# A change to a kernel

A Trainium2 kernel in raw Bass. Each change is traced through the code before it is run; then its result is given, and at the end why.

## The inputs

From the reference program:

~~~python
kernel_name = 'mk_recurrent_d1_jaxref_r8_f075e5'
~~~

The reference program's inputs, by name, type and shape:

~~~text
L0_attn_x: float32 [2, 1024, 128]
L0_attn_W_in: float32 [384, 128]
L0_attn_conv_w: float32 [192, 4]
L0_attn_conv_b: float32 [192]
L0_attn_W_gates: float32 [384, 192]
L0_attn_b_gates: float32 [384]
L0_attn_forget_base: float32 [192]
L0_attn_W_out: float32 [128, 192]
L0_ffn_Wqkv: float32 [6, 128, 3072]
L0_ffn_q_scale: float32 [6, 64]
L0_ffn_k_scale: float32 [6, 64]
L0_ffn_Wo: float32 [6, 1024, 128]
L0_ffn_ln_g: float32 [6, 128]
L0_ffn_ln_b: float32 [6, 128]
L0_ffn_W1: float32 [6, 128, 682]
L0_ffn_b1: float32 [6, 682]
L0_ffn_W2: float32 [6, 341, 128]
L0_ffn_b2: float32 [6, 128]
~~~

## The kernel

This version passes the check below. Parts that the changes do not touch are left out, as marked.

~~~python
import math
from contextlib import ExitStack
from dataclasses import dataclass
import numpy as np
import concourse.bass as bass
from concourse import mybir
F32 = mybir.dt.float32
I32 = mybir.dt.int32
F32R = mybir.dt.float32r
BF16 = mybir.dt.bfloat16
ALU = mybir.AluOpType
ACT = mybir.ActivationFunctionType
AX = mybir.AxisListType
P = 128
B, SEQ, DIM = 2, 1024, 128
TILES = SEQ // P
HIDDEN, CONV_K = 192, 4
HID_LO, HID_HI = P, HIDDEN - P
DEPTH, HEADS, DH, WINDOW = 6, 16, 64, 32
INNER = HEADS * DH
HP = HEADS // 2
FF = int(DIM * 4 * 2 / 3)
FF_CHUNKS = [(c, min(P, FF - c)) for c in range(0, FF, P)]
QK_SCALE = 8.0
MASKED = -1e30
LN_EPS = 1e-5
NORM_FLOOR_SQ = 1e-24
STEPS = DEPTH * TILES
# ... lines 29 to 36 stand in the diff
class Step:
    l: object
    t: int
    @property
    def fixed(self):
        return isinstance(self.l, int)
    @property
    def n(self):
        return self.l * TILES + self.t
    @property
    def tile(self):
        return self.t % TILES
    @property
    def layer(self):
        return self.l + self.t // TILES
    @property
    def first(self):
        return self.fixed and self.n == 0
    @property
    def past_first_layer(self):
        return not self.fixed or self.n >= TILES
    @property
    def last_layer(self):
        return self.fixed and self.l == DEPTH - 1
    def __add__(self, k):
        return Step(self.l, self.t + k)
    def __sub__(self, k):
# ... lines 64 to 87 stand in the diff
    for b in range(B):
        if valid(i - 2):
            order += [("probs", b, f) for f in range(2)]
# ... lines 91 to 93 left out
def pv_order(i):
    order = []
# ... lines 96 to 110 left out
def build(nc, a):
    with ExitStack() as ctx:
        def sb(name, shape, dt=F32):
            return ctx.enter_context(nc.sbuf_tensor(name, shape, dt))
        def sem(name):
            return ctx.enter_context(nc.semaphore(name))
        x = sb("x", [P, B, 1 + SEQ])
        xmid = sb("xmid", [P, B, 1 + SEQ])
        branch = sb("branch", [P, B, SEQ])
        ident = sb("ident", [P, P])
        eps_col = sb("eps_col", [P, 1])
# ... lines 122 to 128 stand in the diff
@dataclass(frozen=True)
class RecurrentTiles:
    w_in: object
    par: object
# ... lines 133 to 138 stand in the diff
            return ctx.enter_context(nc.sbuf_tensor(name, shape, dt))
        def sem(name):
            return ctx.enter_context(nc.semaphore(name))
# ... lines 142 to 158 left out
        with nc.Block() as block:
            @block.sync
            def _(sp):
                xin = a["x"].rearrange("b (t p) d -> p (b t) d", p=P)
                for q in range(X_PARTS):
                    sp.dma_start(xt(q * PART, PART).rearrange('p (t d) -> p t d', d=DIM), xin[:, q * PART:(q + 1) * PART, :]).then_inc(s_x[q], 16)
                sp.dma_start(ident[:, :], a["ident"]).then_inc(s_const, 16)
                sp.dma_start(w.rot[:, :, :], a["rot"]).then_inc(w.consts, 16)
# ... lines 167 to 169 left out
            def _(pool):
                nc.gpsimd.memset(eps_col[:, :], LN_EPS).then_inc(s_set, 1)
                nc.gpsimd.memset(rec.one_col[:, 0:1], 1.0 + 1e-6).then_inc(s_set, 1)
# ... lines 173 to 178 stand in the diff
                    w.split_low(nc.gpsimd, pool, 0, part)
            @block.vector
            def _(dve):
# ... lines 182 to 189 left out
                v.tensor_scalar(ve[:, :], mv[:, :, 1], LN_EPS, None, ALU.add).then_inc(s_ve, 1)
# ... lines 191 to 227 left out
def layer_tiles(nc, ctx, a, xmid):
    def sb(name, shape, dt=F32):
        return ctx.enter_context(nc.sbuf_tensor(name, shape, dt))
    def sem(name):
        return ctx.enter_context(nc.semaphore(name))
# ... lines 233 to 235 left out
    w.w_raw = sb("w_raw", [P, 3 * INNER])
    w.w_hi, w.w_lo = sb("w_hi", [P, 3 * INNER], F32R), sb("w_lo", [P, 3 * INNER], F32R)
    w.qk = per_stream("qk", [P, 2 * INNER])
    w.tokens = w.qk[0][:, :].rearrange("p (t d) -> p t d", d=DIM)
# ... lines 240 to 246 left out
    w.rot = sb("rot", [P, TILES, 4 * DH])
# ... lines 248 to 257 left out
    w.wqkv_in, w.hi_ready, w.lo_ready = [[sem(f"w{n}_{what}") for n in "qkv"] for what in ("loaded", "high", "low")]
# ... lines 259 to 272 left out
        row = a["scales"][bass.ds(l * 4 * DH, 4 * DH)]
# ... lines 274 to 288 left out
        for part in range(3):
# ... lines 290 to 310 left out
def layers(nc, a, x, xmid, branch, ident, w, rec):
    with ExitStack() as ctx:
        def sb(name, shape, dt=F32):
            return ctx.enter_context(nc.sbuf_tensor(name, shape, dt))
        def sem(name):
            return ctx.enter_context(nc.semaphore(name))
        def per_stream(name, shape):
            return [sb(f"{name}{b}", shape) for b in range(B)]
        w_hi, w_lo, wo, w1, w2, ln_gb, b2, b1, rot, scales, centre_w, mean_col, ones, v_own, v_back, qbd, kT, pbd = (
# ... lines 320 to 324 left out
        qk = w.qk
        xsh = per_stream("xsh", [P, P])
        xs_hi, xs_lo = ([sb(f"xs_{n}{b}", [P, P], F32R) for b in range(B)] for n in ("hi", "lo"))
        sq = sb("sq", [P, 2 * INNER])
        ss, rinv = (per_stream(n, [P, 2 * HEADS + B]) for n in ("ss", "rinv"))
        newt, floored, lnv = (sb(n, [P, 2 * HEADS + B]) for n in ("newt", "floored", "log_ss"))
        t2 = sb("t2", [P, 2 * INNER])
        qkr = per_stream("qkr", [P, 2 * INNER])
        v_new = per_stream("v_new", [P, INNER])
# ... lines 334 to 338 left out
        ps_qn = [ctx.enter_context(nc.psum_tensor(f"ps_qn{i}", [P, COLS], F32)) for i in range(2)]
# ... lines 340 to 359 stand in the diff
        VAR = P + B * P
        consts, cleared, centre_ready, lo_ready, wo_in, gb_in, w1_in, w2_in, b2_in = (
            w.consts, w.cleared, w.centre_ready, w.lo_ready, w.wo_in, w.gb_in, w.w1_in, w.w2_in, w.b2_in)
        qn_full, qn_done = [[sem(f"qn_{n}{i}") for i in range(2)] for n in ("filled", "evacuated")]
        tr_full, tr_done = [[sem(f"tr_{n}{i}") for i in range(2)] for n in ("filled", "evacuated")]
        pv_full, pv_done = [[sem(f"pv_{n}{i}") for i in range(2)] for n in ("filled", "evacuated")]
        def streams(name):
            return [sem(f"{name}{b}") for b in range(B)]
        tab_ready, mask_in, mask_ready, fx_in = sem("tab_ready"), sem("mask_loaded"), sem("mask_ready"), sem("fx_shifted")
        x_shifted, xs_high, xs_ready = map(streams, ("x_shifted", "xs_high", "xs_ready"))
        squared, ss_sum, newton, logged, rooted, added, qk_ready = map(streams, (
            "squared", "ss_sum", "newton", "logged", "rooted", "added", "qk_ready"))
        v_carried, v_moved, k_carried = map(streams, ("v_carried", "v_moved", "k_carried"))
        s_full, s_read = sem("scores_filled"), sem("scores_read")
        max_ready, exp_ready, sum_ready, rec_ready, probs_ready = map(streams, (
            "max_ready", "exp_ready", "sum_ready", "rec_ready", "probs_ready"))
# ... lines 376 to 383 stand in the diff
        def after_first(eng, semaphore, value, step):
            if not step.first:
                eng.wait_ge(semaphore, value)
        def wait_fill(eng, sems, order, i, what):
            if exists(order, i, what):
                bank, n = fill(order, i, what)
                eng.wait_ge(sems[bank], n)
# ... lines 391 to 409 left out
        with nc.Block() as block:
            @block.sync
            def _(sp):
# ... lines 413 to 448 left out
                def load_weights(i, b):
# ... lines 450 to 465 left out
                    elif (i.t, b) == (3, 1):
                        wait_fill(sp, qn_full, qn_order, i, ("up", 2))
                        w.load_w1(sp, l)
                        wait_fill(sp, qn_done, qn_order, i, ("up", 2))
# ... lines 470 to 475 left out
                def load_recurrent(i, b):
# ... lines 477 to 490 stand in the diff
                def half(i, b):
# ... lines 492 to 494 left out
                    shift_x(*next_tile(i, b))
# ... lines 496 to 501 stand in the diff
                steps(sp, half)
            @block.tensor
            def _(pe):
                mm, tr = nc.tensor.matmul, nc.tensor.transpose
                def flat(t):
                    return t[:, :, :].rearrange("p b t -> p (b t)")
                def next_bank(i, what):
                    bank, n = fill(qn_order, i, what)
                    ring_free(pe, qn_done, bank, n)
                    return bank
                def qkv(i, b, chunks):
# ... lines 513 to 517 left out
                    for c in chunks:
                        bank = next_bank(i, ("qkv", b, c))
                        part = slice(c * COLS, (c + 1) * COLS)
# ... lines 521 to 631 left out
                def ffn_centre(i):
# ... lines 633 to 637 left out
                    mm(ps_qn[bank][:, 0:B * P], centre_w[:, :], flat(fx), start=True, stop=True).then_inc(qn_full[bank], 1)
                def ffn_up(i, c):
# ... lines 640 to 646 left out
                    bank = next_bank(i, ("up", c))
# ... lines 648 to 709 stand in the diff
                    probs_v(i, b, 1)
# ... lines 711 to 713 left out
                    qkv(i, b, (3,))
# ... lines 715 to 726 stand in the diff
                        qkv(i, b, (4,))
                        ffn_broadcast(i)
# ... lines 729 to 736 stand in the diff
                steps(pe, half)
            @block.scalar
            def _(act):
# ... lines 740 to 749 left out
                def evac_probs(i, b, k):
# ... lines 751 to 758 left out
                    for u in range(2):
                        rows = slice(DH * u, DH * (u + 1))
# ... lines 761 to 835 left out
                def ffn_gelu(i, c):
# ... lines 837 to 840 left out
                    act.wait_ge(qn_full[bank], k)
# ... lines 842 to 844 left out
                    f(hid[0:w, c, :, :].rearrange("p b t -> p (b t)"), ps_qn[bank][0:w, B * P:2 * B * P], ACT.Gelu,
                      bias=b1[0:w, len(FF_CHUNKS) + c:len(FF_CHUNKS) + c + 1], scale=1.0).then_inc(gel_ready, 1)
                def rec_bank(i, what):
# ... lines 848 to 940 stand in the diff
                    wait_fill(act, qn_full, qn_order, Step(l - 1, TILES - 1), ("qkv", 1, 2 * part + 1))
                    w.split_high(round_weights, act, l, part)
                def half(i, b):
                    new_layer = i.t == TILES - 1 and b == 1 and not i.last_layer
                    inverse_root(*norm_tile(i, b), i - 3)
                    evac_probs(i, b, 0)
# ... lines 947 to 953 stand in the diff
                    square(i, b, 2)
                    exps(*softmax_tile(i, b))
# ... lines 956 to 989 stand in the diff
                def rotate(i, b, c):
                    if not valid(i):
                        return
                    k, part = c // 2, slice(c * COLS, (c + 1) * COLS)
                    bank, n = fill(qn_order, i, ("qkv", b, c))
                    if c % 2 == 0:
                        if b:
                            dve.wait_ge(added[0], 2 * i.n + k + 1)
                        elif not i.first:
                            dve.wait_ge(added[1], 2 * i.n + k - 1)
# ... lines 1000 to 1102 left out
                def decay_rates():
                    n = 0
                    fb, tmp = rec.par[:, :, 7:8], soft_tmp
                    def link(ins):
                        nonlocal n
                        n += 1
                        ins.then_inc(softplus, 1)
                        dve.wait_ge(softplus, n)
                    dve.wait_ge(rec_par_in, 16)
                    link(v.tensor_scalar(tmp[0][:, :, :], fb, -1.0, None, ALU.mult))
                    link(v.tensor_tensor(tmp[0][:, :, :], tmp[0][:, :, :], fb, ALU.max))
                    link(v.tensor_scalar(rec.half_b[:, :, :], rec.par[:, :, 5:7], 0.5, None, ALU.mult))
                    dve.wait_ge(softplus_exp, 1)
                    e = tmp[1]
                    link(v.tensor_scalar(tmp[2][:, :, :], e[:, :, :], 2.0, None, ALU.add))
                    link(v.reciprocal(tmp[3][:, :, :], tmp[2][:, :, :]))
                    link(v.tensor_tensor(tmp[3][:, :, :], tmp[3][:, :, :], e[:, :, :], ALU.mult))
                    link(v.tensor_tensor(tmp[4][:, :, :], tmp[3][:, :, :], tmp[3][:, :, :], ALU.mult))
                    link(v.tensor_scalar(tmp[5][:, :, :], tmp[4][:, :, :], 1.0 / 17, 1.0 / 15, ALU.mult, ALU.add))
                    for k in (13, 11, 9, 7, 5, 3, 1):
                        link(v.tensor_tensor(tmp[5][:, :, :], tmp[5][:, :, :], tmp[4][:, :, :], ALU.mult))
                        link(v.tensor_scalar(tmp[5][:, :, :], tmp[5][:, :, :], 1.0 / k, None, ALU.add))
                    link(v.tensor_tensor(tmp[5][:, :, :], tmp[5][:, :, :], tmp[3][:, :, :], ALU.mult))
                    link(v.tensor_scalar(tmp[6][:, :, :], fb, 0.0, None, ALU.max))
                    link(v.tensor_scalar(tmp[5][:, :, :], tmp[5][:, :, :], 2.0, None, ALU.mult))
# ... lines 1128 to 1177 stand in the diff
                    less_max(*soft)
                    for c in range(4):
# ... lines 1180 to 1185 stand in the diff
                        evac_v(i, b, 4)
                        evac_v(i, b, 5)
                    else:
# ... lines 1189 to 1191 left out
                        square_sums(i, b)
# ... lines 1193 to 1201 stand in the diff
            @block.gpsimd
            def _(pool):
                g = nc.gpsimd
                def tables(i):
                    if not valid(i):
                        return
                    if not i.first:
                        for c in (2, 3):
                            wait_fill(pool, qn_done, qn_order, i - 1, ("qkv", 1, c))
# ... lines 1211 to 1214 left out
                def floor(s, b, n):
                    lo, hi = root_span(s, b, n)
# ... lines 1217 to 1272 left out
                def spread_roots(i):
# ... lines 1274 to 1279 left out
                    g.tensor_tensor(diag[:, :, :], ident[:, :].unsqueeze(1).broadcast_to([P, B, P]),
                                    rinv[0][:, 2 * HEADS:].unsqueeze(2).broadcast_to([P, B, P]),
                                    ALU.mult).then_inc(diag_ready, 1)
                def low_x(t, b):
                    if not valid(t):
                        return
# ... lines 1286 to 1304 stand in the diff
                    newton_step(s, other, i - 3)
                    scale(s, other, 1)
                    scale(s, other, 0)
# ... lines 1308 to 1320 left out
                        tables(i + 1)
# ... lines 1322 to 1328 stand in the diff
                g.tensor_copy(mask_bf[:, :, :], fc[:, :, :]).then_inc(mask_ready, 1)
                g.tensor_copy(sel_bf[:, :], fsq[:, 0, :]).then_inc(mask_ready, 1)
                tables(Step(0, 0))
                low_x(Step(0, 0), 0)
                steps(pool, half)
def combine(nc, a, x, branch, ident, w):
    with ExitStack() as ctx:
        def sem(name):
            return ctx.enter_context(nc.semaphore(name))
# ... lines 1338 to 1345 left out
        def quarter(t, q, lead=0):
# ... lines 1347 to 1386 left out
    half = np.arange(0, DH, 2, dtype=f)
# ... lines 1388 to 1392 left out
    scale = np.power(base[None, :], power[:, None]).astype(f)
# ... lines 1394 to 1412 left out
        for row in range(WINDOW):
            spread[:, odd, row, odd, :, row] = 1.0
    return m.reshape(P, 2, P), spread.reshape(P, P)
def kernel(L0_attn_x, L0_attn_W_in, L0_attn_conv_w, L0_attn_conv_b, L0_attn_W_gates, L0_attn_b_gates,
# ... lines 1417 to 1424 left out
    rec_par = np.stack([by_channel[0:HID_LO], np.concatenate([by_channel[HID_LO:], by_channel[HID_LO:]])], 1)
# ... lines 1426 to 1430 left out
    b1 = np.asarray(L0_ffn_b1)
    for c, (r, m) in enumerate(FF_CHUNKS):
        small[:, 0:m, SM_VAL + c] = b1[:, r:r + m]
# ... lines 1434 to 1440 stand in the diff
        "x": arr(L0_attn_x), "w_in_t": arr(np.asarray(L0_attn_W_in).T), "w_gates_t": arr(w_gates_t),
        "w_out_t": arr(np.asarray(L0_attn_W_out).T), "rec_par": arr(rec_par), "Wqkv": arr(L0_ffn_Wqkv), "Wo": arr(L0_ffn_Wo),
# ... lines 1443 to 1449 stand in the diff
    r = run_bass_kernel_spmd(nc, [{f"in_{n}": v for n, v in arrays.items()}], core_ids=[0])
    return r.results[0]["out"]
~~~

## The check

Each version is built for the chip and then run in the instruction-level simulator with its race detector on. The run must end, and the outputs must be finite and agree with the reference within bounds. A version can fail by a data race, a semaphore race, a deadlock, NaN or inf, wrong values, a read of memory that it has not written, or a refusal by the build. The simulator fills memory that was never written with NaN and refuses most reads of bytes that still belong to an earlier tile.

## Change 1, to the kernel above

~~~diff
--- before.py
+++ after.py
@@ -29,8 +29,7 @@
 LOOP = 6
 DRAIN = 5
 COLS = 512
-REC_TILES = 4
-TOK = SEQ // REC_TILES
+REC_START = 42
 SM_G, SM_B, SM_B2, SM_VAL, SM_GATE = 0, 1, 2, 3, 6
 SMALL = 9
 @dataclass(frozen=True)
@@ -64,24 +63,26 @@
         return Step(self.l, self.t - k)
 def valid(step):
     return not step.fixed or 0 <= step.n < STEPS
+HIDDEN_AT, CONV_AT, RATES_AT, SCAN_AT, GATE_AT, OUT_AT = 0, 1, 3, 4, 5, 6
 def rec_tile(i, b, stage):
-    half = 2 * (i.n - STEPS) + b - stage
-    return half // 2 if half % 2 == 0 and 0 <= half // 2 < REC_TILES else None
-HIDDEN_AT, GATES_AT, SCAN_AT, OUT_AT = range(4)
-def rec_fills(i, b, stage, names):
+    half = 2 * (i.n - REC_START) + b - stage
+    return half // 2 if half % 2 == 0 and 0 <= half // 2 < TILES else None
+def rec_step(k, stage):
+    return Step(0, REC_START + k + stage // 2)
+def rec_fills(i, b, stage, *names):
     k = rec_tile(i, b, stage)
-    return [] if k is None else [(name, k, n) for name in names for n in range(2)]
+    return [] if k is None else [(name, k) for name in names]
 def qn_order(i):
     order = []
     for b in range(B):
         new = valid(i)
         up = b == 1 and valid(i - 4)
-        order += rec_fills(i, b, HIDDEN_AT, ["hidden"]) + rec_fills(i, b, GATES_AT, ["gate"])
         order += [("qkv", b, c) for c in range(4)] * new
         order += ["centre"] * (b == 0 and valid(i - 3))
+        order += rec_fills(i, b, HIDDEN_AT, "hidden") + rec_fills(i, b, OUT_AT, "branch")
+        order += rec_fills(i, b, GATE_AT, "gate") + rec_fills(i, b, RATES_AT, "rates0", "rates1")
         order += [("up", 0), ("up", 1)] * up + [("qkv", b, 4)] * new + [("up", 2)] * up
         order += [("qkv", b, 5)] * new
-        order += rec_fills(i, b, GATES_AT, ["rates", "rates_hi"]) + rec_fills(i, b, OUT_AT, ["branch"])
     return order
 def tr_order(i):
     order = []
@@ -122,7 +123,8 @@
         s_const = sem("const_loaded")
         w = layer_tiles(nc, ctx, a, xmid)
         rec = RecurrentTiles(sb("rec_w_in", [P, 2 * HIDDEN]), sb("rec_par", [P, 2, 8]), sb("rec_half_b", [P, 2, 2]),
-                             sb("rec_c4", [P, 2, 1]), sb("rec_one", [P, 2]))
+                             sb("rec_c4", [P, 2, 1]), sb("rec_one", [P, 2]), sb("rec_w_rates", [P, 7 * P]), sb("rec_w_out", [P, 3, P]),
+                             sb("rec_hidden", [P, 3, CONV_K - 1 + P]))
         normalise(nc, a, x, xmid, ident, eps_col, s_const, w, rec)
         layers(nc, a, x, xmid, branch, ident, w, rec)
         combine(nc, a, x, branch, ident, w)
@@ -133,6 +135,9 @@
     half_b: object
     c4: object
     one_col: object
+    w_rates: object
+    w_out: object
+    hidden: object
 def normalise(nc, a, x, xmid, ident, eps_col, s_const, w, rec):
     with ExitStack() as ctx:
         def sb(name, shape, dt=F32):
@@ -173,6 +178,8 @@
                 nc.gpsimd.memset(rec.one_col[:, 1:2], -math.log(2.0)).then_inc(s_set, 1)
                 nc.gpsimd.memset(x[:, :, 0:1], 0.0).then_inc(s_set, 1)
                 w.clear(nc.gpsimd)
+                nc.gpsimd.memset(rec.w_out[:, :, :], 0.0)
+                nc.gpsimd.memset(rec.hidden[:, :, :], 0.0)
                 pool.wait_ge(s_const, 16)
                 for part in range(3):
                     w.split_high(nc.gpsimd.tensor_copy, pool, 0, part)
@@ -340,20 +347,15 @@
         ps_tr = [ctx.enter_context(nc.psum_tensor(f"ps_tr{i}", [P, COLS], F32)) for i in range(2)]
         ps_s = ctx.enter_context(nc.psum_tensor("ps_s", [P, HP, 2, 2 * WINDOW], F32))
         ps_pv = [ctx.enter_context(nc.psum_tensor(f"ps_pv{i}", [P, COLS], F32)) for i in range(2)]
-        late = rot[:, :, :].rearrange("p t d -> p (t d)")
-        gate = w.w_raw[:, :].rearrange("p (g t) -> p g t", g=3)
-        GATE_COLS = 2 * P + B * P
-        wg_lo, wg_hi = late[:, 0:GATE_COLS], late[:, GATE_COLS:2 * GATE_COLS]
-        wo_lo, wo_hi = late[:, 2 * GATE_COLS:2 * GATE_COLS + DIM], late[:, 2 * GATE_COLS + DIM:2 * GATE_COLS + 2 * DIM]
-        def groups(flat, at, width=TOK):
-            return flat[:, at:at + 3 * width].rearrange("p (g t) -> p g t", g=3)
-        LEAD = CONV_K - 1
+        w_low, w_high = rec.w_rates[:, 0:4 * P], rec.w_rates[:, 4 * P:7 * P]
+        LEAD, HIDDEN_COLS = CONV_K - 1, CONV_K - 1 + P
+        def rec_buffer(n):
+            return w.w_raw[:, n * 3 * P:(n + 1) * 3 * P].rearrange("p (g t) -> p g t", g=3)
         soft_tmp = [sb(f"softplus{i}", [P, 2, 1]) for i in range(7)]
-        hidden = [groups(t, 3 * TOK, LEAD + TOK) for t in (t2, qk[1])]
-        conv, decay, admit, drive = groups(qk[1], 0), groups(t2, 0), groups(sq, 0), groups(sq, 3 * TOK)
-        state = [groups(t, 0) for t in v_new]
+        hidden, conv, drive = rec.hidden, [rec_buffer(0), rec_buffer(1)], [rec_buffer(2), rec_buffer(3)]
+        decay, admit, gate = rec_buffer(4), rec_buffer(5), rec_buffer(6)
         def token_tile(k):
-            return slice(k * TOK, (k + 1) * TOK)
+            return slice(k * P, (k + 1) * P)
         def stream_rows(b):
             return slice(HID_HI * b, HID_HI * (b + 1))
         DOWN = slice(P, P + B * P)
@@ -376,8 +378,8 @@
         diag_ready, fxn_ready, gel_ready = map(sem, ("diag_ready", "fxn_ready", "gelu_ready"))
         branch_in, rec_w, rec_wg, rec_par_in = sem("xn_copied"), sem("rec_w_loaded"), sem("rec_gate_w_loaded"), sem("rec_par_loaded")
         softplus, softplus_exp = sem("softplus"), sem("softplus_exp")
-        rec_clear, rec_conv, rec_alpha, rec_var, rec_log, rec_beta, rec_admit, rec_drive, rec_h, rec_gate = map(sem, (
-            "rec_clear", "rec_conv", "rec_alpha", "rec_var", "rec_log", "rec_beta", "rec_admit", "rec_drive", "rec_h", "rec_gate"))
+        rec_conv, rec_alpha, rec_var, rec_log, rec_beta, rec_admit, rec_drive, rec_h, rec_gate = map(sem, (
+            "rec_conv", "rec_alpha", "rec_var", "rec_log", "rec_beta", "rec_admit", "rec_drive", "rec_h", "rec_gate"))
         NEWTON = 5
         def cols(step, lead):
             return slice(step.tile * P + lead, step.tile * P + lead + P)
@@ -477,14 +479,11 @@
                     if (i.n, b) == (1, 0):
                         sp.dma_start(branch[:, :, :], x[:, :, 1:]).then_inc(branch_in, 16)
                         sp.dma_start(rec.w_in[:, :], a["w_in_t"]).then_inc(rec_w, 16)
-                        sp.dma_start(rec.par[:, :, :], a["rec_par"]).then_inc(rec_par_in, 16)
-                    if (i.n, b) == (STEPS - 1, 1):
-                        sp.wait_ge(tab_ready, STEPS)
-                        sp.dma_start(wg_lo, a["w_gates_t"][0:HID_LO, :]).then_inc(rec_wg, 16)
-                        sp.dma_start(wo_lo, a["w_out_t"][0:HID_LO, :]).then_inc(rec_wg, 16)
+                        sp.dma_start(w_low, a["w_gates_t"][0:HID_LO, :]).then_inc(rec_wg, 16)
+                        sp.dma_start(rec.w_out[:, 0, :], a["w_out_t"][0:HID_LO, :]).then_inc(rec_wg, 16)
                         for s in range(B):
-                            sp.dma_start(wg_hi[stream_rows(s), :], a["w_gates_t"][HID_LO:HIDDEN, :]).then_inc(rec_wg, 16)
-                            sp.dma_start(wo_hi[stream_rows(s), :], a["w_out_t"][HID_LO:HIDDEN, :]).then_inc(rec_wg, 16)
+                            sp.dma_start(w_high[stream_rows(s), :], a["w_gates_t"][HID_LO:HIDDEN, s * P:(s + 3) * P]).then_inc(rec_wg, 16)
+                            sp.dma_start(rec.w_out[stream_rows(s), 1 + s, :], a["w_out_t"][HID_LO:HIDDEN, :]).then_inc(rec_wg, 16)
                     if (i.n, b) == (STEPS, 1):
                         sp.wait_ge(qk_ready[0], 2 * STEPS)
                         sp.dma_start(w.tokens[:, :, :], a["x"].rearrange("b (t p) d -> p (b t) d", p=P)).then_inc(w.tokens_in, 16)
@@ -496,6 +495,7 @@
                     carry_k(i, b)
                     move_v(i, b)
                     load_weights(i, b)
+                sp.dma_start(rec.par[:, :, :], a["rec_par"]).then_inc(rec_par_in, 16)
                 sp.dma_start(fc[:, :, :], a["mask"]).then_inc(mask_in, 16)
                 sp.dma_start(fsq[:, 0, :], a["sel"]).then_inc(mask_in, 16)
                 shift_x(Step(0, 0), 0)
@@ -648,62 +648,62 @@
                     mm(ps_qn[bank][0:w, 0:B * P], w1[:, r:r + w], flat(fxn), start=True, stop=True)
                     mm(ps_qn[bank][0:w, B * P:2 * B * P], w1[:, FF + r:FF + r + w], flat(fxn),
                        start=True, stop=True).then_inc(qn_full[bank], 1)
-                def rec_from_x(i, b, what, stage, c0):
-                    k = rec_tile(i, b, stage)
+                def rec_hidden(i, b):
+                    k = rec_tile(i, b, HIDDEN_AT)
                     if k is None:
                         return
-                    if (what, k) == ("hidden", 0):
+                    if k == 0:
                         pe.wait_ge(rec_w, 16)
                         pe.wait_ge(branch_in, 16)
-                    bank = next_bank(i, (what, k, 0))
-                    mm(ps_qn[bank][:, :].rearrange("p (b t) -> p b t", b=B), rec.w_in[:, c0:c0 + HID_LO], branch[:, :, token_tile(k)],
-                       start=True, stop=True).then_inc(qn_full[bank], 1)
-                    bank = next_bank(i, (what, k, 1))
+                    lead = LEAD if k else 0
+                    tokens = slice(k * P - lead, (k + 1) * P)
+                    bank = next_bank(i, ("hidden", k))
+                    out = ps_qn[bank][:, 0:3 * HIDDEN_COLS].rearrange("p (g t) -> p g t", g=3)[:, :, LEAD - lead:]
+                    mm(out[:, 0:B, :], rec.w_in[:, HIDDEN:HIDDEN + HID_LO], branch[:, :, tokens], start=True, stop=True)
                     for s in range(B):
-                        last = mm(ps_qn[bank][stream_rows(s), 0:TOK], rec.w_in[:, c0 + HID_LO:c0 + HIDDEN], branch[:, s, token_tile(k)],
-                                  start=True, stop=True)
+                        last = mm(out[stream_rows(s), 2, :], rec.w_in[:, HIDDEN + HID_LO:2 * HIDDEN], branch[:, s, tokens], start=True, stop=True)
                     last.then_inc(qn_full[bank], 1)
-                def rec_low(out, weights, tile, s):
-                    mm(out, weights, tile[:, s, :], start=True, stop=False)
-                def rec_high(out, weights, tile, s):
-                    return mm(out, weights[stream_rows(s), :], tile[stream_rows(s), 2, :], start=False, stop=True)
+                def rec_gate_projection(i, b):
+                    k = rec_tile(i, b, GATE_AT)
+                    if k is None:
+                        return
+                    bank = next_bank(i, ("gate", k))
+                    out = ps_qn[bank][:, 0:3 * P].rearrange("p (g t) -> p g t", g=3)
+                    mm(out[:, 0:B, :], rec.w_in[:, 0:HID_LO], branch[:, :, token_tile(k)], start=True, stop=True)
+                    for s in range(B):
+                        last = mm(out[stream_rows(s), 2, :], rec.w_in[:, HID_LO:HIDDEN], branch[:, s, token_tile(k)], start=True, stop=True)
+                    last.then_inc(qn_full[bank], 1)
                 def rec_rates(i, b):
-                    k = rec_tile(i, b, GATES_AT)
+                    k = rec_tile(i, b, RATES_AT)
                     if k is None:
                         return
                     if k == 0:
                         pe.wait_ge(rec_wg, 6 * 16)
                     pe.wait_ge(rec_conv, 2 * CONV_K * (k + 1))
-                    banks = [next_bank(i, ("rates", k, s)) for s in range(B)]
-                    for what in range(2):
-                        part, c = slice(what * TOK, (what + 1) * TOK), slice(what * P, (what + 1) * P)
+                    y, banks = conv[k % 2], [next_bank(i, (what, k)) for what in ("rates0", "rates1")]
+                    out = [ps_qn[bank][:, 0:3 * P].rearrange("p (g t) -> p g t", g=3) for bank in banks]
+                    for g in range(3):
                         for s in range(B):
-                            rec_low(ps_qn[banks[s]][:, part], wg_lo[:, c], conv, s)
+                            c = 3 * s if g == 2 else g + 1
+                            mm(out[s][:, g, :], w_low[:, c * P:(c + 1) * P], y[:, s, :], start=True, stop=False)
                         for s in range(B):
-                            last = rec_high(ps_qn[banks[s]][:, part], wg_hi[:, c], conv, s)
-                            if what == 1:
+                            rows, c = stream_rows(s), 2 * s if g == 2 else g + 1 - s
+                            last = mm(out[s][:, g, :], w_high[rows, c * P:(c + 1) * P], y[rows, 2, :], start=False, stop=True)
+                            if g == 2:
                                 last.then_inc(qn_full[banks[s]], 1)
-                    banks = [next_bank(i, ("rates_hi", k, s)) for s in range(B)]
-                    cs = [slice((2 + s) * P, (3 + s) * P) for s in range(B)]
-                    for s in range(B):
-                        rec_low(ps_qn[banks[s]][:, 0:TOK], wg_lo[:, cs[s]], conv, s)
-                    for s in range(B):
-                        rec_high(ps_qn[banks[s]][:, 0:TOK], wg_hi[:, cs[s]], conv, s).then_inc(qn_full[banks[s]], 1)
                 def rec_output(i, b):
                     k = rec_tile(i, b, OUT_AT)
                     if k is None:
                         return
                     pe.wait_ge(rec_gate, k + 1)
-                    tile = gate[:, :, token_tile(k)]
-                    banks = [next_bank(i, ("branch", k, s)) for s in range(B)]
+                    bank = next_bank(i, ("branch", k))
+                    out = ps_qn[bank][:, 0:B * P].rearrange("p (s t) -> p s t", s=B)
+                    mm(out, rec.w_out[:, 0, :], gate[:, 0:B, :], start=True, stop=False)
                     for s in range(B):
-                        rec_low(ps_qn[banks[s]][:, 0:TOK], wo_lo, tile, s)
-                    for s in range(B):
-                        rec_high(ps_qn[banks[s]][:, 0:TOK], wo_hi, tile, s).then_inc(qn_full[banks[s]], 1)
+                        last = mm(out[:, s, :], rec.w_out[:, 1 + s, :], gate[:, 2, :], start=False, stop=(s == B - 1))
+                    last.then_inc(qn_full[bank], 1)
                 def half(i, b):
                     transpose_probs(i, b)
-                    rec_from_x(i, b, "hidden", HIDDEN_AT, HIDDEN)
-                    rec_from_x(i, b, "gate", GATES_AT, 0)
                     qkv(i, b, (0, 1))
                     probs_v(i, b, 0)
                     mask(i, b)
@@ -715,12 +715,16 @@
                     if b == 0:
                         ffn_centre(i)
                         transpose_qk(i, b, 1)
+                        rec_hidden(i, b)
                         out_projection(i, b)
+                        rec_output(i, b)
                         transpose_qk(i, b, 0)
                         qkv(i, b, (4,))
                     else:
                         out_projection(i, b)
+                        rec_gate_projection(i, b)
                         transpose_qk(i, b, 1)
+                        rec_rates(i, b)
                         ffn_up(i, 0)
                         ffn_up(i, 1)
                         transpose_qk(i, b, 0)
@@ -729,8 +733,6 @@
                         ffn_up(i, 2)
                     qkv(i, b, (5,))
                     scores(i, b)
-                    rec_rates(i, b)
-                    rec_output(i, b)
                 pe.wait_ge(cleared, 1)
                 pe.wait_ge(centre_ready, 1)
                 pe.wait_ge(mask_ready, 2)
@@ -848,93 +850,75 @@
                     bank, n = fill(qn_order, i, what)
                     act.wait_ge(qn_full[bank], n)
                     return bank
-                def both_streams(bank):
-                    return ps_qn[bank][:, :].rearrange("p (b t) -> p b t", b=B)
+                def rec_groups(bank, width=P):
+                    return ps_qn[bank][:, 0:3 * width].rearrange("p (g t) -> p g t", g=3)
+                def rec_softplus():
+                    act.wait_ge(softplus, 2)
+                    f(soft_tmp[1][:, :, :], soft_tmp[0][:, :, :], ACT.Exp, scale=-1.0).then_inc(softplus_exp, 1)
                 def rec_hidden(i, b):
                     k = rec_tile(i, b, HIDDEN_AT)
                     if k is None:
                         return
-                    tile, old = hidden[k % 2], hidden[(k - 1) % 2]
-                    if k == 0:
-                        act.wait_ge(rec_clear, 1)
-                        act.wait_ge(added[1], 2 * STEPS)
-                    else:
-                        if k == 1:
-                            act.wait_ge(qk_ready[1], 2 * STEPS)
-                        else:
-                            act.wait_ge(rec_conv, 2 * CONV_K * (k - 1))
-                        for n in range(2):
-                            wait_fill(act, qn_done, qn_order, i - 1, ("hidden", k - 1, n))
-                        f(tile[:, :, 0:LEAD], old[:, :, TOK:TOK + LEAD], ACT.Copy)
-                    bank = rec_bank(i, ("hidden", k, 0))
-                    f(tile[:, 0:B, LEAD:], both_streams(bank), ACT.Copy).then_inc(qn_done[bank], 1)
-                    bank = rec_bank(i, ("hidden", k, 1))
-                    f(tile[:, 2, LEAD:], ps_qn[bank][:, 0:TOK], ACT.Copy).then_inc(qn_done[bank], 1)
+                    if k > 0:
+                        act.wait_ge(rec_conv, 2 * CONV_K * k)
+                    lead = LEAD if k else 0
+                    bank = rec_bank(i, ("hidden", k))
+                    f(hidden[:, :, LEAD - lead:], rec_groups(bank, HIDDEN_COLS)[:, :, LEAD - lead:], ACT.Copy).then_inc(qn_done[bank], 1)
                 def rec_gelu(i, b):
-                    k = rec_tile(i, b, GATES_AT)
+                    k = rec_tile(i, b, GATE_AT)
                     if k is None:
                         return
-                    if k == 0:
-                        act.wait_ge(lo_ready[2], DEPTH)
-                    bank = rec_bank(i, ("gate", k, 0))
-                    f(gate[:, 0:B, token_tile(k)], both_streams(bank), ACT.Gelu).then_inc(qn_done[bank], 1)
-                    bank = rec_bank(i, ("gate", k, 1))
-                    f(gate[:, 2, token_tile(k)], ps_qn[bank][:, 0:TOK], ACT.Gelu).then_inc(qn_done[bank], 1)
+                    if k > 0:
+                        wait_fill(act, qn_full, qn_order, rec_step(k - 1, OUT_AT), ("branch", k - 1))
+                    bank = rec_bank(i, ("gate", k))
+                    f(gate, rec_groups(bank), ACT.Gelu).then_inc(qn_done[bank], 1)
                 def rec_tanh(i, b):
-                    k = rec_tile(i, b, GATES_AT)
+                    k = rec_tile(i, b, RATES_AT)
                     if k is None:
                         return
                     if k == 0:
                         act.wait_ge(softplus, 3)
-                        act.wait_ge(ss_sum[1], STEPS)
                     else:
                         act.wait_ge(rec_h, 3 * k)
                     for s in range(B):
-                        bank = rec_bank(i, ("rates", k, s))
-                        f(decay[:, s, :], ps_qn[bank][:, 0:TOK], ACT.Tanh, bias=rec.half_b[:, 0, 0:1], scale=0.5)
-                        f(admit[:, s, :], ps_qn[bank][:, TOK:2 * TOK], ACT.Tanh, bias=rec.half_b[:, 0, 1:2],
-                          scale=0.5).then_inc(qn_done[bank], 1)
-                    for s in range(B):
-                        bank = rec_bank(i, ("rates_hi", k, s))
-                        mine, other = stream_rows(s), stream_rows(1 - s)
-                        f(decay[mine, 2, :], ps_qn[bank][mine, 0:TOK], ACT.Tanh, bias=rec.half_b[mine, 1, 0:1], scale=0.5)
-                        f(admit[mine, 2, :], ps_qn[bank][other, 0:TOK], ACT.Tanh, bias=rec.half_b[other, 1, 1:2],
-                          scale=0.5).then_inc(qn_done[bank], 1)
+                        bank = rec_bank(i, (f"rates{s}", k))
+                        z, mine, other = rec_groups(bank), stream_rows(s), stream_rows(1 - s)
+                        f(decay[:, s, :], z[:, 0, :], ACT.Tanh, bias=rec.half_b[:, 0, 0:1], scale=0.5)
+                        f(admit[:, s, :], z[:, 1, :], ACT.Tanh, bias=rec.half_b[:, 0, 1:2], scale=0.5)
+                        f(decay[mine, 2, :], z[mine, 2, :], ACT.Tanh, bias=rec.half_b[mine, 1, 0:1], scale=0.5)
+                        f(admit[mine, 2, :], z[other, 2, :], ACT.Tanh, bias=rec.half_b[other, 1, 1:2], scale=0.5).then_inc(qn_done[bank], 1)
                 def rec_decay(i, b):
-                    k = rec_tile(i, b, GATES_AT)
+                    k = rec_tile(i, b, SCAN_AT)
                     if k is None:
                         return
                     if k == 0:
                         act.wait_ge(softplus, 27)
-                    for s in range(B):
-                        wait_fill(act, qn_done, qn_order, i, ("rates", k, s))
-                    f(decay[:, 0:B, :], decay[:, 0:B, :], ACT.Exp, bias=rec.c4[:, 0, :], scale=rec.c4[:, 0, :]).then_inc(rec_alpha, 1)
-                    for s in range(B):
-                        wait_fill(act, qn_done, qn_order, i, ("rates_hi", k, s))
-                    f(decay[:, 2, :], decay[:, 2, :], ACT.Exp, bias=rec.c4[:, 1, :], scale=rec.c4[:, 1, :]).then_inc(rec_alpha, 1)
-                def rec_softplus(i, b):
-                    if rec_tile(i, b, HIDDEN_AT) == 0:
-                        act.wait_ge(softplus, 2)
-                        f(soft_tmp[1][:, :, :], soft_tmp[0][:, :, :], ACT.Exp, scale=-1.0).then_inc(softplus_exp, 1)
+                    for what in ("rates0", "rates1"):
+                        wait_fill(act, qn_done, qn_order, rec_step(k, RATES_AT), (what, k))
+                    for pg, rows in ((0, slice(0, B)), (1, slice(B, 3))):
+                        f(decay[:, rows, :], decay[:, rows, :], ACT.Exp, bias=rec.c4[:, pg, :], scale=rec.c4[:, pg, :]).then_inc(rec_alpha, 1)
+                    if k >= 2:
+                        act.wait_ge(rec_gate, k - 1)
+                    act.wait_ge(rec_alpha, 2 * (k + 1))
+                    f(drive[k % 2], decay, ACT.Square).then_inc(rec_var, 1)
+                def rec_beta_log(i, b):
+                    k = rec_tile(i, b, SCAN_AT)
+                    if k is None:
+                        return
+                    act.wait_ge(rec_var, k + 1)
+                    f(drive[k % 2], drive[k % 2], ACT.Ln, bias=rec.one_col[:, 0:1], scale=-1.0).then_inc(rec_log, 1)
                 def rec_beta_half(i, b):
                     k = rec_tile(i, b, SCAN_AT)
                     if k is None:
                         return
-                    act.wait_ge(rec_alpha, 2 * (k + 1))
-                    if k > 0:
-                        act.wait_ge(rec_h, 3 * k)
-                    f(drive, decay, ACT.Square).then_inc(rec_var, 1)
-                    act.wait_ge(rec_var, k + 1)
-                    f(drive, drive, ACT.Ln, bias=rec.one_col[:, 0:1], scale=-1.0).then_inc(rec_log, 1)
                     act.wait_ge(rec_log, k + 1)
-                    f(drive, drive, ACT.Exp, bias=rec.one_col[:, 1:2], scale=0.5).then_inc(rec_beta, 1)
+                    f(drive[k % 2], drive[k % 2], ACT.Exp, bias=rec.one_col[:, 1:2], scale=0.5).then_inc(rec_beta, 1)
                 def rec_output(i, b):
                     k = rec_tile(i, b, OUT_AT)
                     if k is None:
                         return
-                    for s in range(B):
-                        bank = rec_bank(i, ("branch", k, s))
-                        f(branch[:, s, token_tile(k)], ps_qn[bank][:, 0:TOK], ACT.Copy).then_inc(qn_done[bank], 1)
+                    bank = rec_bank(i, ("branch", k))
+                    f(branch[:, :, token_tile(k)], rec_groups(bank)[:, 0:B, :], ACT.Copy).then_inc(qn_done[bank], 1)
                 def round_weights(out, weights):
                     return f(out, weights, ACT.Copy)
                 def split_high(l, part):
@@ -947,7 +931,6 @@
                     square(i, b, 0)
                     evac_probs(i, b, 1)
                     square(i, b, 1)
-                    rec_hidden(i, b)
                     evac_pv(i, b)
                     if i.t == 0 and b == 0 and i.past_first_layer:
                         split_high(i.layer, 2)
@@ -956,34 +939,35 @@
                     square(i, b, 3)
                     if b == 0:
                         ffn_square(i)
-                    rec_softplus(i, b)
-                    rec_beta_half(i, b)
                     if b == 1 and valid(i - 4):
                         nc.scalar.preload_act_table(ACT.Gelu)
                     rec_gelu(i, b)
                     evac_k(i, b)
+                    rec_tanh(i, b)
                     if b == 1:
                         ffn_gelu(i, 0)
                         ffn_gelu(i, 1)
                     round_x(*next_tile(i, b))
+                    rec_decay(i, b)
+                    rec_hidden(i, b)
+                    rec_beta_log(i, b)
+                    rec_output(i, b)
+                    rec_beta_half(i, b)
                     if new_layer:
                         split_high(i.layer + 1, 0)
                     evac_q(i, b)
                     if b == 1:
                         ffn_gelu(i, 2)
-                    rec_tanh(i, b)
                     if b == 1 and valid(i - 4):
                         nc.scalar.preload_act_table_set("natural_log_exp_and_others")
                     if new_layer:
                         split_high(i.layer + 1, 1)
-                    rec_decay(i, b)
-                    rec_output(i, b)
                 act.wait_ge(cleared, 1)
                 round_x(Step(0, 0), 0)
                 nc.scalar.preload_act_table_set("natural_log_exp_and_others")
+                rec_softplus()
                 steps(act, half)
-                for s in range(B):
-                    wait_fill(act, qn_done, qn_order, Step(DEPTH - 1, TILES + DRAIN - 1), ("branch", REC_TILES - 1, s))
+                wait_fill(act, qn_done, qn_order, rec_step(TILES - 1, OUT_AT), ("branch", TILES - 1))
             @block.vector
             def _(dve):
                 v = nc.vector
@@ -1128,50 +1112,39 @@
                     link(v.tensor_tensor(tmp[6][:, :, :], tmp[6][:, :, :], tmp[5][:, :, :], ALU.add))
                     link(v.tensor_scalar(rec.c4[:, :, :], tmp[6][:, :, :], -4.0, None, ALU.mult))
                 def rec_conv1d(i, b):
-                    k = rec_tile(i, b, HIDDEN_AT)
+                    k = rec_tile(i, b, CONV_AT)
                     if k is None:
                         return
                     if k == 0:
-                        decay_rates()
-                        dve.wait_ge(qk_ready[1], 2 * STEPS)
-                    else:
-                        dve.wait_ge(rec_admit, k)
-                    for n in range(2):
-                        wait_fill(dve, qn_done, qn_order, i, ("hidden", k, n))
+                        dve.wait_ge(lo_ready[2], DEPTH)
+                    if k >= 2:
+                        dve.wait_ge(rec_admit, k - 1)
+                    wait_fill(dve, qn_done, qn_order, rec_step(k, HIDDEN_AT), ("hidden", k))
                     for c in range(CONV_K):
                         for pg, rows in ((0, slice(0, B)), (1, slice(B, 3))):
-                            src, y = hidden[k % 2][:, rows, c:c + TOK], conv[:, rows, :]
+                            src, y = hidden[:, rows, c:c + P], conv[k % 2][:, rows, :]
                             if c == 0:
                                 v.tensor_scalar(y, src, rec.par[:, pg, 0:1], rec.par[:, pg, 4:5], ALU.mult, ALU.add).then_inc(rec_conv, 1)
                             else:
                                 dve.wait_ge(rec_conv, 2 * CONV_K * k + 2 * (c - 1) + pg + 1)
                                 v.scalar_tensor_tensor(y, src, rec.par[:, pg, c:c + 1], y, ALU.mult, ALU.add).then_inc(rec_conv, 1)
-                def rec_admit_conv(i, b):
-                    k = rec_tile(i, b, GATES_AT)
-                    if k is None:
-                        return
-                    for name in ("rates", "rates_hi"):
-                        for s in range(B):
-                            wait_fill(dve, qn_done, qn_order, i, (name, k, s))
-                    v.scalar_tensor_tensor(admit, admit, 1.0, conv, ALU.add, ALU.mult).then_inc(rec_admit, 1)
                 def rec_scan(i, b):
                     k = rec_tile(i, b, SCAN_AT)
                     if k is None:
                         return
+                    for what in ("rates0", "rates1"):
+                        wait_fill(dve, qn_done, qn_order, rec_step(k, RATES_AT), (what, k))
+                    v.scalar_tensor_tensor(admit, admit, 1.0, conv[k % 2], ALU.add, ALU.mult).then_inc(rec_admit, 1)
                     dve.wait_ge(rec_admit, k + 1)
                     dve.wait_ge(rec_beta, k + 1)
-                    v.tensor_tensor(drive, drive, admit, ALU.mult).then_inc(rec_drive, 1)
+                    h = drive[k % 2]
+                    v.tensor_tensor(h, h, admit, ALU.mult).then_inc(rec_drive, 1)
                     dve.wait_ge(rec_drive, k + 1)
-                    if k < B:
-                        dve.wait_ge(v_moved[k], STEPS * 32)
-                        dve.wait_ge(v_carried[k], STEPS * 16)
-                    else:
-                        dve.wait_ge(rec_gate, k - 1)
                     if k > 0:
                         dve.wait_ge(rec_h, 3 * k)
                     for c in range(3):
-                        first = 0.0 if k == 0 else state[(k - 1) % 2][:, c, TOK - 1:TOK]
-                        v.tensor_tensor_scan(state[k % 2][:, c, :], decay[:, c, :], drive[:, c, :], first, ALU.mult, ALU.add).then_inc(rec_h, 1)
+                        first = 0.0 if k == 0 else drive[(k - 1) % 2][:, c, P - 1:P]
+                        v.tensor_tensor_scan(h[:, c, :], decay[:, c, :], h[:, c, :], first, ALU.mult, ALU.add).then_inc(rec_h, 1)
                 def half(i, b):
                     soft = softmax_tile(i, b)
                     maxima(*soft)
@@ -1180,6 +1153,7 @@
                         rotate(i, b, c)
                     row_sums(*soft)
                     row_recips(*soft)
+                    rec_conv1d(i, b)
                     if b == 0:
                         square_sums(i, b)
                         take_out0(i)
@@ -1193,9 +1167,8 @@
                         ffn_gate(i, 2)
                         evac_v(i, b, 5)
                         take_out1(i)
-                    rec_conv1d(i, b)
-                    rec_admit_conv(i, b)
                     rec_scan(i, b)
+                decay_rates()
                 dve.wait_ge(consts, 16)
                 steps(dve, half)
                 wait_fill(dve, pv_done, pv_order, Step(DEPTH - 1, TILES + DRAIN - 1), ("out", 0))
@@ -1286,19 +1259,13 @@
                     pool.wait_ge(xs_high[b], t.n + 1)
                     g.tensor_tensor(xs_lo[b][:, :], xsh[b][:, :], xs_hi[b][:, :].bitcast(F32),
                                     ALU.subtract).then_inc(xs_ready[b], 1)
-                def rec_clear_lead(i, b):
-                    if (i.n, b) == (STEPS - 1, 1):
-                        pool.wait_ge(added[1], 2 * STEPS)
-                        g.memset(hidden[0][:, :, 0:LEAD], 0.0).then_inc(rec_clear, 1)
                 def rec_gated(i, b):
-                    k = rec_tile(i, b, SCAN_AT)
+                    k = rec_tile(i, b, GATE_AT)
                     if k is None:
                         return
-                    for n in range(2):
-                        wait_fill(pool, qn_done, qn_order, i - 1, ("gate", k, n))
+                    wait_fill(pool, qn_done, qn_order, i, ("gate", k))
                     pool.wait_ge(rec_h, 3 * (k + 1))
-                    part = gate[:, :, token_tile(k)]
-                    g.tensor_tensor(part, part, state[k % 2], ALU.mult).then_inc(rec_gate, 1)
+                    g.tensor_tensor(gate, gate, drive[k % 2], ALU.mult).then_inc(rec_gate, 1)
                 def half(i, b):
                     s, other = norm_tile(i, b)
                     new_layer = i.t == TILES - 1 and b == 1 and not i.last_layer
@@ -1322,7 +1289,6 @@
                     floor(i, b, i - 3)
                     if new_layer:
                         w.split_low(g, pool, i.layer + 1, 1)
-                    rec_clear_lead(i, b)
                     rec_gated(i, b)
                 pool.wait_ge(consts, 16)
                 pool.wait_ge(mask_in, 2 * 16)
@@ -1434,7 +1400,7 @@
         small[:, 0:m, SM_GATE + c] = b1[:, FF + r:FF + r + m]
     gates_t = np.asarray(L0_attn_W_gates).T
     forget, admit = gates_t[:, 0:HIDDEN], gates_t[:, HIDDEN:]
-    w_gates_t = np.concatenate([forget[:, 0:HID_LO], admit[:, 0:HID_LO], forget[:, HID_LO:], admit[:, HID_LO:],
+    w_gates_t = np.concatenate([forget[:, HID_LO:], admit[:, HID_LO:], forget[:, 0:HID_LO], admit[:, 0:HID_LO],
                                 admit[:, HID_LO:], forget[:, HID_LO:]], 1)
     mask, sel = mask_constants()
     arrays = {
@@ -1443,7 +1409,7 @@
         "W1": arr(L0_ffn_W1), "W2": arr(L0_ffn_W2), "scales": arr(scales), "small": small,
         "rot": rotary_constants(), "mask": mask, "sel": sel, "no_keys": np.zeros((P, HP, WINDOW), np.float32), "ident": np.eye(P, dtype=np.float32),
     }
-    nc = bacc.Bacc("TRN2", target_bir_lowering=False, num_devices=1)
+    nc = bacc.Bacc("TRN2", target_bir_lowering=False, num_devices=1, dynamic_dma_scratch_size=1024)
     aps = {n: nc.dram_tensor(f"in_{n}", v.shape, F32, kind="ExternalInput").ap() for n, v in arrays.items()}
     aps["out"] = nc.dram_tensor("out", (B, SEQ, DIM), F32, kind="ExternalOutput").ap()
     build(nc, aps)
~~~

### Trace

1. The diff in order.
- Constants: REC_TILES and TOK go, REC_START = 42 comes in, and recurrent tiles are now 128 tokens.
- Stages become HIDDEN 0, CONV 1, RATES 3, SCAN 4, GATE 5, OUT 6. `rec_step` is added, and `qn_order` moves recurrent fills behind the centre fill.
- `rec.w_rates`, `rec.w_out` and `rec.hidden` are new SBUF. Pool memsets the last two.
- conv, drive, decay, admit and gate become slices of `w.w_raw`. The `rot`, `t2`, `sq`, `qk[1]` and `v_new` aliases go.
- `rec_clear` goes.
- SP loads gate and out weights at step 1 and `rec.par` before the steps.
- The PE, ACT, DVE and Pool recurrent functions are rewritten and moved.
- The host column order of `w_gates_t` changes, and the DMA scratch becomes 1024.

2. Space. `w_rates` is 7·128·4 = 3584 B, `w_out` 1536 B and `hidden` 3·131·4 = 1572 B, 6692 B in all. The Trainium skill's SBUF page gives the default descriptor carveout as 16 KiB for SWDGE rings. The DMAs printed here are issued from `sp`, and the skill says HWDGE does not use those rings. The cut frees more than the growth. `w_raw` has 3072 columns; seven buffers of 384 end at 2688.

3. Schedule. `half = 2*(n-42)+b-stage` puts tile k at: hidden (42+k, b0), conv (42+k, b1), rates (43+k, b1), scan (44+k, b0), gate (44+k, b1), out (45+k, b0). For k=7, out falls at n=52. That equals Step(5, 12).n = 40+12, the last step that the DVE tail names. `rec_step` agrees: RATES 42+k+1, OUT 42+k+3, HIDDEN 42+k.

4. Does PE take banks in the order `qn_order` lists?
- For b0 the list is qkv 0–3, centre, hidden, branch, qkv 4, qkv 5. PE runs `ffn_centre`, `rec_hidden`, `rec_output`, qkv 4, qkv 5.
- For b1 the list is qkv 0–3, gate, rates0, rates1, up 0, up 1, qkv 4, up 2, qkv 5. PE runs the gate projection, `rec_rates`, the ups, qkv 4, up 2, qkv 5.

The two match. The bodies of `fill` and `steps` are left out.

5. Does the two-bank ring deadlock?
- b0: hidden needs qkv 3 evacuated, branch needs centre, qkv 4 needs hidden, qkv 5 needs branch. ACT runs `ffn_square`, `evac_k`, `round_x`, `rec_decay`, `rec_hidden`, `rec_output`, then `evac_q`. The q transpose that `evac_q` needs follows PE `rec_output` and precedes qkv 4, so it does not need ACT's later work.
- b1: rates1 needs gate evacuated, and up 0 needs rates0. ACT runs `rec_gelu`, `evac_k`, `rec_tanh`, then `ffn_gelu`, the same order as PE.

DVE's end-of-half scan waits for `rec_beta`, which ACT posts before `evac_q`. Pool's gated product waits for gelu in its own half and for the scan one half earlier. `rec_output` consumes it in the next half. No cycle appears.

6. Is `w_raw` still being read by the weight split when conv writes it? Tile 0 of conv runs in layer 5 (n=42) behind `dve.wait_ge(lo_ready[2], DEPTH)`. Part 2 is the last part Pool splits, and the low part needs the high part first. Conv lies in columns 0:768, whose splits came earlier on Pool. ACT's first writes to buffers 4, 5 and 6 follow a PE fill, and PE waited for `rec_conv`, so that wait carries over.

7. Reuse of the buffers, tile by tile.
- hidden: ACT k waits for `rec_conv` 8k, so all of conv k-1's reads are done.
- conv: DVE k=2 waits for `rec_admit` 1. Admit 0 waited for the rates evacuation, hence for PE's reads of conv[0].
- decay and admit: tanh k waits for `rec_h` 3k, so scan k-1 is done.
- drive: Square k waits for `rec_gate` k-1, so Pool has read tile k-2. Does scan k-1 still need the last column of k-2? ACT's earlier `rec_h` 3k wait covers it.
- gate: gelu k waits for branch k-1 to be full, after PE read gate k-1.

8. Is hidden's lead written? Pool's `memset(rec.hidden...)` zeros all 131 columns in the earlier block. For k=0 ACT writes only `[:, :, 3:]`, leaving three zeros. For k=1 the projection recomputes tokens 125..255, 131 columns. Is `branch` intact there? ACT overwrites tile k at 45+k; hidden k+1 reads its tail at 43+k and gate reads it at 44+k, both earlier in PE's queue than the branch fill.

9. The memsets carry no increment of their own. They stand in `normalise`, and their users are in the following block at step 1 for the DMA and step 42 for hidden. Later Pool work there also posts `lo_ready`. How a Block ends is not printed, but `x` passes between the blocks in the same way, written by the first and copied by SP in the second. No unordered pair follows from the printed lines.

10. Gate weights. Host blocks are 0 = [forget_hi|admit_hi], 1 = forget_lo, 2 = admit_lo, 3 = [admit_hi|forget_hi].
- Low rows use block g+1, or 3s for g=2.
- High rows hold blocks s..s+2. Index g+1-s gives block g+1; index 2s gives block 3s.

For s=1, g=2, forget sits in rows 64:128, `mine`, and admit in `other`, as the tanh lines read them. Six DMAs give 96, which is the wait.

11. PSUM. Hidden takes 393 columns, rates and gate 384, branch 256, each within one bank. The Trainium skill's PSUM page says `first_mm` clears bits over the bank and quadrants but leaves data. In `rec_rates` each group's low and high pair finishes before the next g starts in that bank. In `rec_output` one start covers both streams, then each stream's high product adds. `w_out` rows outside the stream are zeroed, so K=128 over `gate[:, 2, :]` picks the right half.

12. Softplus at the start. SP loads `rec.par` first; DVE links 1 and 2, ACT waits for 2 and posts `softplus_exp`, DVE continues. The links count 3 + 1 + 5 + 14 + 4 = 27, the value `rec_decay` waits for. `half_b` is link 3, awaited by tanh. No engine waits in a circle.

13. Same-engine ordering. Exp, Square, Ln and Exp on ACT are joined by `rec_alpha`, `rec_var` and `rec_log`. Admit, drive and scan on DVE wait for `rec_admit`, `rec_drive` and `rec_h`. The in-place scan reads and writes the same elements at the same positions. Pool operands are all in SBUF.

14. No fault is established. The riskiest new access is recurrent storage in `w_raw` while layer 5 runs, closed by `dve.wait_ge(lo_ready[2], DEPTH)`. What remains uncertain is the unseen fill counting and the smaller scratch. The forecast is a pass.

Verdict before the run: it passes the check (chance of passing: 77 in 100).

### Result

The version passed the check. It also gave the right result on a Trainium2 chip.

## Why change 1 passed

A near version failed with a data race:

~~~text
PsumBankConflict: PSUM bank conflict (core 0): PE WRITE(ps_qn1) and the earlier PE WRITE(ps_qn1) both use PSUM bank 1, partitions 0-31, and nothing orders them: the earlier instruction is PE instruction #10410 and engine PE is only synchronized with PE instructions through #10390. PSUM collision: two Tensor Engine matmuls from different row tiles (stationary operands at SBUF partitions 64 and 0, tiling mode 64x128) write the same PSUM bank quadrant (partitions 0-127 and 0-127) without ordering. The PE array runs different row tiles of one tiling mode concurrently; on trn2 this is NRT error 1004 (PSUM_COLLISION) at 4 or more fp32 columns per matmul and silently wrong sums at 1-2 columns.
[cut]
~~~

From that version to this one (the hunks that bear on the fault; 4 others are left out):

~~~diff
--- before.py
+++ after.py
@@ -681,17 +681,15 @@
                         pe.wait_ge(rec_wg, 6 * 16)
                     pe.wait_ge(rec_conv, 2 * CONV_K * (k + 1))
-                    y, banks = conv[k % 2], [next_bank(i, (what, k)) for what in ("decay", "admit")]
+                    y, banks = conv[k % 2], [next_bank(i, (what, k)) for what in ("rates0", "rates1")]
                     out = [ps_qn[bank][:, 0:3 * P].rearrange("p (g t) -> p g t", g=3) for bank in banks]
-                    for n in range(2):
-                        mm(out[n][:, 0:B, :], w_low[:, (n + 1) * P:(n + 2) * P], y[:, 0:B, :], start=True, stop=False)
-                    for turn in range(2):
+                    for g in range(3):
                         for s in range(B):
-                            n, rows = (s + turn) % 2, stream_rows(s)
-                            mm(out[n][:, s, :], w_high[rows, (n + 1 - s) * P:(n + 2 - s) * P], y[rows, 2, :], start=False, stop=(turn == 1))
-                    for s in range(B):
-                        mm(out[s][:, 2, :], w_low[:, 3 * s * P:(3 * s + 1) * P], y[:, s, :], start=True, stop=False)
-                    for s in range(B):
-                        rows = stream_rows(s)
-                        mm(out[s][:, 2, :], w_high[rows, 2 * s * P:(2 * s + 1) * P], y[rows, 2, :], start=False, stop=True).then_inc(qn_full[banks[s]], 1)
+                            c = 3 * s if g == 2 else g + 1
+                            mm(out[s][:, g, :], w_low[:, c * P:(c + 1) * P], y[:, s, :], start=True, stop=False)
+                        for s in range(B):
+                            rows, c = stream_rows(s), 2 * s if g == 2 else g + 1 - s
+                            last = mm(out[s][:, g, :], w_high[rows, c * P:(c + 1) * P], y[rows, 2, :], start=False, stop=True)
+                            if g == 2:
+                                last.then_inc(qn_full[banks[s]], 1)
                 def rec_output(i, b):
                     k = rec_tile(i, b, OUT_AT)
~~~

The rule is that two matmuls from different row tiles of one tiling mode must not write one PSUM bank quadrant unordered. The message states it, and the Trainium skill's PSUM page agrees, giving error 1004 or silently wrong sums.

The easiest place to break it is the K=64 high product in `rec_rates`, because `w_high[rows, ...]` starts at partition 0 for s=0 and at 64 for s=1. The line that keeps it right is `mm(out[s][:, g, :], w_high[rows, c * P:(c + 1) * P], y[rows, 2, :], start=False, stop=True)`. The bank index and the row tile are both s, so within this fill each bank receives high products from one row tile only. The low products use all 128 rows.

The near version took `n, rows = (s + turn) % 2, stream_rows(s)`. Its order was `out[0]` from rows 0, `out[1]` from rows 64, `out[1]` from rows 0, `out[0]` from rows 64. Each bank met both tiles with no wait between. The message names operands at 64 and 0 in mode 64x128 on `ps_qn1`, likely one of these pairs.

`rec_output` avoids row tiles altogether: its zero-padded `rec.w_out[:, 1 + s, :]` makes the products K=128. This version passed in the simulator and gave the right result on the chip; no chip run of the near version is shown.

The trace in hindsight. The forecast was right, but no step tested row tiles against banks, the point on which the near version failed. Step 11 came nearest: it checked widths, flags and the K=128 output product.

Step 12 is false in its split, "3 + 1 + 5 + 14 + 4". The printed links are 3 before the `softplus_exp` wait, 5 after it, 14 in the loop and 5 at the end, which still gives 27.

Steps 4 and 5 rest on the left-out `fill` and `steps`, step 9 on how a Block ends, and step 2 on the builder's scratch. The run settles that these doubts brought no failure.

To carry over. When a change splits a contraction into K=64 halves at partitions 0 and 64, list which row tile writes each PSUM bank, in issue order, and check that no bank receives both tiles without an ordering between them.
